# A change to a kernel

A Trainium2 kernel in raw Bass. Each change is traced through the code before it is run; then its result is given, and at the end why.

## The inputs

The reference program's inputs, by name, type and shape:

~~~text
dense_ctx: float32 [1024, 16]
ids: int32 [1024, 39]
tbl_0: float32 [12500, 16]
tbl_1: float32 [125000, 16]
tbl_2: float32 [1250, 16]
tbl_3: float32 [12500, 16]
tbl_4: float32 [12500, 16]
tbl_5: float32 [125000, 16]
tbl_6: float32 [12500, 16]
tbl_7: float32 [1250, 16]
tbl_8: float32 [1000, 16]
tbl_9: float32 [12500, 16]
tbl_10: float32 [125000, 16]
tbl_11: float32 [1250, 16]
tbl_12: float32 [12500, 16]
tbl_13: float32 [1250, 16]
tbl_14: float32 [125000, 16]
tbl_15: float32 [1000, 16]
tbl_16: float32 [12500, 16]
tbl_17: float32 [1250, 16]
tbl_18: float32 [1000, 16]
tbl_19: float32 [1000, 16]
tbl_20: float32 [1250, 16]
tbl_21: float32 [1000, 16]
tbl_22: float32 [1250, 16]
tbl_23: float32 [1000, 16]
tbl_24: float32 [125000, 16]
tbl_25: float32 [125000, 16]
tbl_26: float32 [1000, 16]
tbl_27: float32 [125000, 16]
tbl_28: float32 [125000, 16]
tbl_29: float32 [12500, 16]
tbl_30: float32 [1250, 16]
tbl_31: float32 [12500, 16]
tbl_32: float32 [1000, 16]
tbl_33: float32 [1000, 16]
tbl_34: float32 [12500, 16]
tbl_35: float32 [1250, 16]
tbl_36: float32 [125000, 16]
tbl_37: float32 [1250, 16]
tbl_38: float32 [1000, 16]
W_top1: float32 [272, 512]
b_top1: float32 [512]
W_top2: float32 [512, 256]
b_top2: float32 [256]
W_top3: float32 [256, 1]
L0_rec_W0: float32 [1521, 128]
L0_rec_W1: float32 [4992, 128]
~~~

## The kernel

This version passes the check below. Lines that stand in the diff are not repeated here, as marked.

~~~python
from contextlib import ExitStack
import numpy as np
# ... lines 3 to 8 stand in the diff
ALU = mybir.AluOpType
ACT = mybir.ActivationFunctionType
P = 128
BATCH = 1024
NF = 39
D = 16
NO = 128
ND = 16
H1, H2 = 512, 256
# ... lines 18 to 108 stand in the diff
        def bank(name, *shape):
# ... lines 110 to 123 stand in the diff
        b1_sb = sb("b1_sb", [P, MLP1])
# ... lines 125 to 149 stand in the diff
            return slice(at, at + len(groups) * GB), slice(groups[0] * GB, (groups[-1] + 1) * GB)
        ids_loaded = [sem(f"ids_loaded{i}") for i in range(2)]
# ... lines 152 to 172 stand in the diff
        prod_done = sem("prod_done")
        prod_ready = sem("prod_ready")
        l2_done = sem("l2_done")
        outs_ready = sem("outs_ready")
        mlp_done = sem("mlp_done")
# ... lines 178 to 211 stand in the diff
                sp.dma_start(out[batch, :].rearrange("b a -> a b"), y[0:1, batch]).then_inc(stored, 16)
# ... lines 213 to 267 stand in the diff
                    g = 2 * half + i
                    for q in range(STRIPS):
                        r = slice(64 * q, 64 * q + 64)
                        last = nc.tensor.matmul(prod_ps[:, q, i * OWNERS * NM:(i + 1) * OWNERS * NM],
                                                x1t[r, s % 2, g, :],
                                                xb[r, s % 2, g, :, :].rearrange("p b m -> p (b m)"),
                                                start=True, stop=True)
                last.then_inc(prod_done, 1)
# ... lines 276 to 287 stand in the diff
                if end == NF:
# ... lines 289 to 302 stand in the diff
                    for layer in range(2):
                        at = WT1_AT + layer * H1 + i * P
                        last = nc.tensor.matmul(bank_ps, weights[:, at:at + P], outs[:, layer, cols],
                                                start=False, stop=layer == 1)
                elif i < MLP1 + MLP2:
                    for j in range(MLP1):
                        at = WT2_AT + j * H2 + (i - MLP1) * P
                        last = nc.tensor.matmul(bank_ps, weights[:, at:at + P], h1[:, j, cols],
                                                start=j == 0, stop=j == MLP1 - 1)
                else:
                    for j in range(MLP2):
                        last = nc.tensor.matmul(bank_ps[0:1, :], wt3_sb[:, j:j + 1], h2[:, j, cols],
# ... lines 315 to 366 stand in the diff
            multiply_layers(end, 1)
            top_layers(3, 3)
            layer2(GROUPS - 1, 0, 13)
            top_layers(3, 4)
            layer2(GROUPS - 1, 13, 26)
            top_layers(3, 5)
            layer2(GROUPS - 1, 26, NF)
            top_layers(3, 6)
            for i in range(MLP):
# ... lines 376 to 404 stand in the diff
                act.wait_ge(prod_done, 2 * s + half + 1)
                if s % GROUP == 0 and half == 0 and g >= 2:
                    act.wait_ge(l2_done, g - 1)
                b = s % GROUP * STEP + half * (STEP // 2)
                nc.scalar.copy(prod[:, g % 2, :, b:b + STEP // 2].rearrange("p m (q b) -> p m q b", q=STRIPS),
                               prod_ps[:, :, 0:2 * OWNERS * NM].rearrange("p q (b m) -> p m q b", m=NM)
                               ).then_inc(prod_ready, 1)
            def copy_outs(g):
                at = slice(g % 2 * GB, (g % 2 + 1) * GB)
                if g in (2, 4, 6):
                    act.wait_ge(mlp_done, MLP * (g // 2 - 1) + MLP1)
                nc.scalar.copy(outs[:, 0, at], prod[:, g % 2, NF, :])
                act.wait_ge(l2_done, g + 1)
# ... lines 418 to 425 stand in the diff
                    j = i - MLP1
                    last = nc.scalar.activation(h2[:, j, cols], bank_ps, ACT.Relu, bias=b2_sb[:, j:j + 1])
                else:
# ... lines 429 to 459 stand in the diff
            copy_prod(end, 1)
            for i in range(3, MLP - 1):
                end_top(3, i)
            copy_outs(GROUPS - 1)
            end_top(3, MLP - 1)
            for i in range(MLP):
# ... lines 466 to 534 stand in the diff
    nc = bacc.Bacc("TRN2", target_bir_lowering=False, num_devices=1)
    arrays = {}
    def given(name, a):
        name = "in_" + name
        arrays[name] = np.ascontiguousarray(a)
# ... lines 540 to 563 stand in the diff
            given("wt1", wt1[:2 * NO]), given("wt1d", wt1[2 * NO:]), given("wt2", inputs["W_top2"]),
# ... lines 565 to 572 stand in the diff
~~~

## The check

Each version is built for the chip and then run in the instruction-level simulator with its race detector on. The run must end, and the outputs must be finite and agree with the reference within bounds. A version can fail by a data race, a semaphore race, a deadlock, NaN or inf, wrong values, a read of memory that it has not written, or a refusal by the build. The simulator fills memory that was never written with NaN and refuses most reads of bytes that still belong to an earlier tile.

## Change 1, to the kernel above

~~~diff
--- before.py
+++ after.py
@@ -3,6 +3,7 @@
 import concourse.bass as bass
 from concourse import mybir
 F32 = mybir.dt.float32
+F32R = mybir.dt.float32r
 BF16 = mybir.dt.bfloat16
 I32 = mybir.dt.int32
 U32 = mybir.dt.uint32
@@ -18,91 +19,46 @@
 STEP = 32
 STEPS = BATCH // STEP
 COLS = STEP * D
-QUADS = 4
-SLOTS = 10
 GROUP = 4
 GROUPS = STEPS // GROUP
 GB = GROUP * STEP
 BLOCKS = COLS // P
 STRIPS = 2
 OWNERS = 4
+MAIN, EXTRA = 36, 3
+SLOTS = MAIN * STEP // P
+GATHERS = EXTRA + GROUP * SLOTS
+EMBS = 6
 NM = NF + 1
-PRODUCTS = NF * (NF + 1) // 2
-CHUNKS = -(-PRODUCTS // P)
-SMALL_AT = 2
-SMALL = 16
-FULL = [c for c in range(CHUNKS) if c != SMALL_AT]
-SMALL_ROWS = slice(32, 64)
-SMALL_FIELDS = [(32 + i) % NF for i in range(SMALL)]
-FREE_ROWS = 38, 42
-TOP = 2 * SLOTS
-UPPER, LOWER = (0, 3, 5), (1, 4, 6)
-ZS = 4
-PICKS = 1 + CHUNKS
-RING = 7
-EMBS = 3
+AGAIN_P = 96
+ROWS = NM + AGAIN_P * SLOTS // STEP
+SCRATCH = 4
+BANDS = 3
+CHUNKS = 7
+K = NM * BANDS
+PIECES = ((0,), (1, 2), (3, 4), (5, 6))
+SPLIT = 3
+SPLIT_CHUNKS = sum(len(p) for p in PIECES[:SPLIT])
+NP = len(PIECES)
+ZS = 3
+SHARES = ((0, 32), (32, 40))
 WT1_AT = 0
 WT2_AT = 2 * H1
 WTD_AT = WT2_AT + H1 // P * H2
 WEIGHTS = WTD_AT + H1
 MLP1, MLP2 = H1 // P, H2 // P
 MLP = MLP1 + MLP2 + 1
-L2_FIELDS = (5, 6, 2)
+L2_FIELDS = (4, 5, 4)
 L2_STEP = sum(L2_FIELDS)
 TOPS = [((0, 1), 12), ((2, 3), 20), ((4, 5), 28), ((6,), None), ((7,), None)]
-def pair_rows():
-    fields = np.full(P, -1)
-    fields[0:32] = np.arange(32)
-    fields[32:32 + SMALL] = SMALL_FIELDS
-    free = np.flatnonzero(fields < 0)
-    fields[free] = ([TOP - 1 - i % TOP for i in range(FREE_ROWS[0])] +
-                    [TOP + i % (NF - TOP) for i in range(FREE_ROWS[1])])
-    rows = [np.flatnonzero(fields == m) for m in range(NF)]
-    room = {(m, part): len(rows[m]) * len(part) for m in range(NF) for part in (UPPER, LOWER)}
-    room |= {(m, (SMALL_AT,)): 1 for m in SMALL_FIELDS}
-    taken = {place: [] for place in room}
-    def places(pair):
-        for m, p in {pair, pair[::-1]}:
-            yield m, UPPER if p < TOP else LOWER
-            if m in SMALL_FIELDS:
-                yield m, (SMALL_AT,)
-    def put(pair, seen):
-        for place in sorted(places(pair)):
-            if place in seen:
-                continue
-            seen.add(place)
-            if len(taken[place]) < room[place]:
-                taken[place].append(pair)
-                return True
-            for other in list(taken[place]):
-                if put(other, seen):
-                    taken[place].remove(other)
-                    taken[place].append(pair)
-                    return True
-        return False
-    for m in range(NF):
-        for p in range(m, NF):
-            assert put((m, p), set())
-    products = []
-    for (m, part), pairs in taken.items():
-        spots = [(row, c) for row in rows[m] for c in part]
-        if part == (SMALL_AT,):
-            spots = [(32 + SMALL_FIELDS.index(m), SMALL_AT)]
-        products += [(row, c, m, pair[1] if pair[0] == m else pair[0]) for (row, c), pair in zip(spots, pairs)]
-    return fields, products
+TOP_BLOCKS = (3, 2, 1, 1)
 def constants():
-    fields, products = pair_rows()
-    def part_rows(field):
-        return [32 * (field // SLOTS) + part * SLOTS + field % SLOTS for part in range(3)]
-    select = np.zeros((P, 1 + CHUNKS, P), np.float32)
-    for row in range(P):
-        select[part_rows(fields[row]), 0, row] = 1
-    for row, c, m, p in products:
-        select[part_rows(p), 1 + c, row] = 1
+    pick = np.zeros((P, NM), np.float32)
+    pick[BANDS * np.arange(NM), np.arange(NM)] = 1
     own = np.zeros((STRIPS, OWNERS, D, OWNERS), np.float32)
     own[:, range(OWNERS), :, range(OWNERS)] = 1
-    return select, own.reshape(P, OWNERS), np.eye(P, dtype=np.float32)
-def build(nc, ids, tables, dense, w0a, w0b, w1, wt1, wt1d, wt2, wt3, b1, b2, select_d, own_d, eye_d, out):
+    return np.eye(P, dtype=np.float32), pick, own.reshape(P, OWNERS)
+def build(nc, ids, tables, dense, w0a, w0b, w1, wt1, wt1d, wt2, wt3, b1, b2, eye_d, pick_d, own_d, x_d, out):
     with ExitStack() as ctx:
         def sb(name, shape, dt=F32):
             return ctx.enter_context(nc.sbuf_tensor(name, shape, dt))
@@ -110,14 +66,16 @@
             return ctx.enter_context(nc.psum_tensor(name, [P, *shape], F32))
         def sem(name):
             return ctx.enter_context(nc.semaphore(name))
-        idx = sb("idx", [P, 1 + STEPS, SLOTS], I32)
-        rows_at = sb("rows_at", [P, STEPS, SLOTS], I32)
-        select_f = sb("select_f", [P, 1 + CHUNKS, P])
-        select = sb("select", [P, 1 + CHUNKS, P], BF16)
+        idx = sb("idx", [P, 1 + GROUPS, GATHERS], I32)
+        rows_at = sb("rows_at", [P, GROUPS, GATHERS], I32)
         own = sb("own", [P, OWNERS])
         eye = sb("eye", [P, P])
+        pick = sb("pick", [P, NM])
+        zero = sb("zero", [STEP, D])
         ws_a = sb("ws_a", [P, CHUNKS, NO])
         ws_b = sb("ws_b", [P, CHUNKS, NO])
+        ws_h = sb("ws_h", [P, CHUNKS, NO], F32R)
+        ws_l = sb("ws_l", [P, CHUNKS, NO], F32R)
         w1_sb = sb("w1_sb", [P, NF, NO])
         weights = sb("weights", [P, WEIGHTS])
         wt3_sb = sb("wt3_sb", [P, MLP2])
@@ -125,25 +83,24 @@
         b2_sb = sb("b2_sb", [P, MLP2])
         dense_sb = sb("dense_sb", [P, BATCH])
         emb = sb("emb", [P, EMBS, SLOTS, D])
-        rest = sb("rest", [P, D, SLOTS])
-        parts = sb("parts", [P, D, 32], BF16)
-        x3 = sb("x3", [P, 2, COLS], BF16)
-        first = sb("first", [P, 2, COLS])
-        products = sb("products", [P, RING, COLS])
+        extra = sb("extra", [P, 2, EXTRA, D])
+        first = sb("first", [P, ZS, COLS])
+        z = sb("z", [P, ZS, CHUNKS, COLS])
+        high = sb("high", [P, SPLIT_CHUNKS, COLS], F32R)
+        low = sb("low", [P, SPLIT_CHUNKS, COLS], F32R)
         xb = sb("xb", [P, 2, BLOCKS, OWNERS, NM])
+        x1 = sb("x1", [P, 2, COLS])
         x1t = sb("x1t", [P, 2, BLOCKS, NO])
         prod = sb("prod", [P, 2, NM, GB])
         outs = sb("outs", [P, 2, 2 * GB])
         h1 = sb("h1", [P, MLP1, 2 * GB])
         h2 = sb("h2", [P, MLP2, 2 * GB])
         y = sb("y", [1, BATCH])
-        z_ps = [bank(f"z_ps{i}", COLS) for i in range(ZS)]
-        x1t_ps = bank("x1t_ps", COLS)
-        l2_ps = bank("l2_ps", COLS)
+        x1_ps = [bank(f"x1_ps{i}", COLS) for i in range(2)]
+        x_ps = bank("x_ps", BLOCKS * NM)
         prod_ps = bank("prod_ps", STRIPS, 512)
-        x_ps = prod_ps[:, 0, 2 * OWNERS * NM:2 * OWNERS * NM + BLOCKS * NM]
-        def top_bank(u, i):
-            return l2_ps[:, 2 * GB:4 * GB] if TOPS[u][1] else z_ps[(MLP * u + i) % 2][:, 0:GB]
+        l2_ps = bank("l2_ps", 512)
+        mlp_ps = [bank(f"mlp_ps{i}", 512) for i in range(2)]
         def top_columns(u):
             groups = TOPS[u][0]
             at = groups[0] % 2 * GB
@@ -152,21 +109,21 @@
         ids_ready = sem("ids_ready")
         ws_loaded = sem("ws_loaded")
         consts_loaded = sem("consts_loaded")
+        w1_loaded = sem("w1_loaded")
         weights_loaded = sem("weights_loaded")
         zeroed = sem("zeroed")
-        selects_ready = sem("selects_ready")
+        zeros_written = sem("zeros_written")
         ws_ready = sem("ws_ready")
         gathered = [sem(f"gathered{i}") for i in range(EMBS)]
-        hi_ready = sem("hi_ready")
-        rest_ready = sem("rest_ready")
-        mid_ready = sem("mid_ready")
-        lo_ready = sem("lo_ready")
-        turned = sem("turned")
-        first_picked = sem("first_picked")
-        first_ready = sem("first_ready")
-        picked = sem("picked")
+        extra_gathered = [sem(f"extra_gathered{i}") for i in range(2)]
+        written = sem("written")
+        loaded = [[sem(f"loaded{i}_{j}") for j in range(NP)] for i in range(ZS)]
         made = sem("made")
+        split_high = sem("split_high")
+        split_low = sem("split_low")
         used = sem("used")
+        x1_ready = sem("x1_ready")
+        x1_turned = sem("x1_turned")
         x1t_ready = sem("x1t_ready")
         x_turned = sem("x_turned")
         xb_ready = sem("xb_ready")
@@ -178,34 +135,92 @@
         mlp_copied = sem("mlp_copied")
         stored = sem("stored")
         CONSTS = 3
-        WEIGHT_LOADS = 8
-        def z_bank(c):
-            return z_ps[(1 + c) % ZS]
-        def top_layers_in(s):
-            return next((u for u, (_, at) in enumerate(TOPS) if at == s), None)
+        WRITES = 3
+        W1_LOADS, W1_FIELDS = 4, 10
+        WEIGHT_LOADS = 7
+        def chunks_of(piece):
+            return slice(PIECES[piece][0], PIECES[piece][-1] + 1)
+        def loads_of(piece):
+            return len(SHARES) * (2 if piece == 0 else 1)
         def layer2_in(s):
             return s // GROUP - 1 if s % GROUP and s > GROUP else None
+        def top_blocks_in(s):
+            for u, (_, at) in enumerate(TOPS):
+                if at is not None and at <= s < at + len(TOP_BLOCKS):
+                    begin = sum(TOP_BLOCKS[:s - at])
+                    return u, range(begin, begin + TOP_BLOCKS[s - at])
+            return None, range(0)
         block = ctx.enter_context(nc.Block())
         @block.sync
         def _(sp):
-            sp.dma_start(idx[:, 0:1 + GROUP, :], ids[:, 0:1 + GROUP, :]).then_inc(ids_loaded[0], 16)
-            sp.dma_start(select_f[:, :, :], select_d).then_inc(consts_loaded, 16)
+            def write(s):
+                at = s % SCRATCH
+                main = emb[:, s % EMBS, :, :].rearrange("p j d -> p (j d)")
+                sp.wait_ge(gathered[s % EMBS], 16 * SLOTS * (s // EMBS + 1))
+                sp.dma_start(x_d[at, 0:MAIN, :].rearrange("f (a e) -> (f a e)", e=D).rearrange("(p e) -> p e", p=P),
+                             main).then_inc(written, 16)
+                sp.dma_start(x_d[at, NM:ROWS, :].rearrange("f e -> (f e)").rearrange("(p e) -> p e", p=AGAIN_P),
+                             main[0:AGAIN_P, :]).then_inc(written, 16)
+                g = s // GROUP
+                sp.wait_ge(extra_gathered[g % 2], 16 * EXTRA * (g // 2 + 1))
+                p = s % GROUP * STEP
+                sp.dma_start(x_d[at, MAIN:NF, :].rearrange("k (b e) -> b k e", e=D),
+                             extra[p:p + STEP, g % 2, :, :]).then_inc(written, 16)
+            def load_rows(s, out, share, band, begin, count):
+                f0, f1 = share
+                base = x_d[s % SCRATCH, f0 + begin:f0 + begin + 1, :]
+                rows = bass.AP(base.tensor, base.offset,
+                               [[COLS, f1 - f0], [band * COLS, BANDS], [1, count * COLS]])
+                sp.dma_start(out[BANDS * f0:BANDS * f1, :].rearrange("(f q) e -> f q e", q=BANDS), rows
+                             ).then_inc(loaded[s % ZS][0 if band == 0 else piece_of(begin)], 16)
+            def piece_of(c):
+                return next(i for i, p in enumerate(PIECES) if c in p)
+            def load(s):
+                sp.wait_ge(written, 16 * WRITES * (s + 1))
+                if s == 0:
+                    sp.wait_ge(zeros_written, 16 * SCRATCH)
+                if s >= ZS:
+                    sp.wait_ge(used, NP * (s - ZS + 1))
+                    sp.wait_ge(x_turned, s - ZS + 1)
+                for share in SHARES:
+                    load_rows(s, first[:, s % ZS, :], share, 0, 0, 1)
+                for piece, chunks in enumerate(PIECES):
+                    for share in SHARES:
+                        load_rows(s, z[:, s % ZS, chunks_of(piece), :].rearrange("p c e -> p (c e)"), share, CHUNKS,
+                                  chunks[0], len(chunks))
+            sp.dma_start(idx[:, 0:2, :], ids[:, 0:2, :]).then_inc(ids_loaded[0], 16)
             sp.dma_start(eye[:, :], eye_d).then_inc(consts_loaded, 16)
+            sp.dma_start(pick[:, :], pick_d).then_inc(consts_loaded, 16)
             sp.dma_start(own[:, :], own_d).then_inc(consts_loaded, 16)
             sp.dma_start(ws_a[:, :, :], w0a).then_inc(ws_loaded, 16)
             sp.dma_start(ws_b[:, :, :], w0b).then_inc(ws_loaded, 16)
-            sp.dma_start(idx[:, 1 + GROUP:, :], ids[:, 1 + GROUP:, :]).then_inc(ids_loaded[1], 16)
-            sp.wait_ge(hi_ready, 2)
-            sp.dma_start(w1_sb[:, :, :], w1.rearrange("(m n) o -> n m o", n=NO)).then_inc(weights_loaded, 16)
-            sp.dma_start(weights[:, WT1_AT:WT2_AT].rearrange("p (c h) -> p c h", h=H1),
-                         wt1.rearrange("(c p) h -> p c h", p=P)).then_inc(weights_loaded, 16)
-            sp.dma_start(weights[:, WT2_AT:WTD_AT].rearrange("p (c h) -> p c h", h=H2),
-                         wt2.rearrange("(c p) h -> p c h", p=P)).then_inc(weights_loaded, 16)
-            sp.dma_start(weights[0:ND, WTD_AT:WEIGHTS], wt1d).then_inc(weights_loaded, 16)
-            sp.dma_start(wt3_sb[:, :], wt3).then_inc(weights_loaded, 16)
-            sp.dma_start(b1_sb[:, :], b1).then_inc(weights_loaded, 16)
-            sp.dma_start(b2_sb[:, :], b2).then_inc(weights_loaded, 16)
-            sp.dma_start(dense_sb[0:ND, :], dense).then_inc(weights_loaded, 16)
+            sp.dma_start(idx[:, 2:, :], ids[:, 2:, :]).then_inc(ids_loaded[1], 16)
+            sp.wait_ge(zeroed, 1)
+            for i in range(SCRATCH):
+                sp.dma_start(x_d[i, NF, :].rearrange("(b e) -> b e", e=D), zero[:, :]).then_inc(zeros_written, 16)
+            for s in range(STEPS):
+                if s >= SCRATCH:
+                    for piece in range(NP):
+                        old = s - SCRATCH
+                        sp.wait_ge(loaded[old % ZS][piece], 16 * loads_of(piece) * (old // ZS + 1))
+                write(s)
+                load(s)
+                if s < W1_LOADS:
+                    m = slice(s * W1_FIELDS, min((s + 1) * W1_FIELDS, NF))
+                    sp.dma_start(w1_sb[:, m, :], w1.rearrange("(m n) o -> n m o", n=NO)[:, m, :]
+                                 ).then_inc(w1_loaded, 16)
+                if s == W1_LOADS:
+                    sp.dma_start(weights[:, WT1_AT:WT2_AT].rearrange("p (c h) -> p c h", h=H1),
+                                 wt1.rearrange("(c p) h -> p c h", p=P)).then_inc(weights_loaded, 16)
+                    sp.dma_start(b1_sb[:, :], b1).then_inc(weights_loaded, 16)
+                    sp.dma_start(b2_sb[:, :], b2).then_inc(weights_loaded, 16)
+                if s == W1_LOADS + 1:
+                    sp.dma_start(weights[:, WT2_AT:WTD_AT].rearrange("p (c h) -> p c h", h=H2),
+                                 wt2.rearrange("(c p) h -> p c h", p=P)).then_inc(weights_loaded, 16)
+                    sp.dma_start(wt3_sb[:, :], wt3).then_inc(weights_loaded, 16)
+                if s == W1_LOADS + 2:
+                    sp.dma_start(weights[0:ND, WTD_AT:WEIGHTS], wt1d).then_inc(weights_loaded, 16)
+                    sp.dma_start(dense_sb[0:ND, :], dense).then_inc(weights_loaded, 16)
             for u in range(len(TOPS)):
                 batch = top_columns(u)[1]
                 sp.wait_ge(mlp_copied, MLP * (u + 1))
@@ -213,55 +228,64 @@
             sp.wait_ge(stored, 16 * len(TOPS))
         @block.gpsimd
         def _(pool):
-            for s in range(STEPS):
-                if s == 0:
-                    pool.wait_ge(ids_ready, 1)
-                    pool.wait_ge(zeroed, 1)
-                if s == GROUP:
-                    pool.wait_ge(ids_ready, 2)
-                if s >= EMBS:
-                    pool.wait_ge(rest_ready, s - EMBS + 1)
-                for j in range(SLOTS):
-                    rows = P if j < SLOTS - 1 else P - 32
+            for g in range(GROUPS):
+                pool.wait_ge(ids_ready, min(g + 1, 2))
+                if g >= 2:
+                    pool.wait_ge(written, 16 * WRITES * GROUP * (g - 1))
+                for k in range(EXTRA):
                     pool.indirect_dma_start(
-                        emb[0:rows, s % EMBS, j, :], None, tables,
-                        bass.IndirectOffsetOnAxis(ap=rows_at[0:rows, s, j:j + 1].bitcast(U32), axis=0),
-                    ).then_inc(gathered[s % EMBS], 16)
+                        extra[:, g % 2, k, :], None, tables,
+                        bass.IndirectOffsetOnAxis(ap=rows_at[:, g, k:k + 1].bitcast(U32), axis=0),
+                    ).then_inc(extra_gathered[g % 2], 16)
+                for s in range(GROUP * g, GROUP * (g + 1)):
+                    if s >= EMBS:
+                        pool.wait_ge(written, 16 * WRITES * (s - EMBS + 1))
+                    for j in range(SLOTS):
+                        at = EXTRA + s % GROUP * SLOTS + j
+                        pool.indirect_dma_start(
+                            emb[:, s % EMBS, j, :], None, tables,
+                            bass.IndirectOffsetOnAxis(ap=rows_at[:, g, at:at + 1].bitcast(U32), axis=0),
+                        ).then_inc(gathered[s % EMBS], 16)
         @block.tensor
         def _(pe):
-            def pick_first(s):
-                pe.wait_ge(turned, s + 1)
-                nc.tensor.matmul(z_bank(-1)[:, :], select[:, 0, :], x3[:, s % 2, :],
-                                 start=True, stop=True).then_inc(first_picked, 1)
-            def pick(s, c):
-                half = slice(0, 64) if c in UPPER else slice(64, P) if c in LOWER else slice(0, P)
-                to = SMALL_ROWS if c == SMALL_AT else slice(0, P)
-                nc.tensor.matmul(z_bank(c)[to, :], select[half, 1 + c, to], x3[half, s % 2, :],
-                                 start=True, stop=True).then_inc(picked, 1)
-            def wait_made(s, c):
-                pe.wait_ge(made, CHUNKS * s + c + 1)
-            def layer1(s, c):
-                n, rows = CHUNKS * s + c, SMALL_ROWS if c == SMALL_AT else slice(0, P)
-                wait_made(s, c)
-                if c == 0 and s:
-                    pe.wait_ge(x1t_ready, s)
+            def layer1(s, piece):
+                out_ps = x1_ps[s % 2]
+                if piece == 0 and s >= 2:
+                    pe.wait_ge(x1t_ready, s - 1)
+                if piece < SPLIT:
+                    pe.wait_ge(split_low, SPLIT * s + piece + 1)
+                else:
+                    pe.wait_ge(made, NP * s + piece + 1)
+                for c in PIECES[piece]:
+                    start, stop = c == 0, c == CHUNKS - 1
+                    if piece < SPLIT:
+                        nc.tensor.matmul(out_ps[:, :], ws_h[0:K, c, :], high[0:K, c, :], start=start, stop=False)
+                        nc.tensor.matmul(out_ps[:, :], ws_l[0:K, c, :], high[0:K, c, :], start=False, stop=False)
+                        last = nc.tensor.matmul(out_ps[:, :], ws_h[0:K, c, :], low[0:K, c, :], start=False, stop=stop)
+                    else:
+                        last = nc.tensor.matmul(out_ps[:, :], ws_a[0:K, c, :], z[0:K, s % ZS, c, :],
+                                                start=start, stop=stop)
+                last.then_inc(used, 1)
+            def turn_x1(s):
+                pe.wait_ge(x1_ready, s + 1)
                 for g in range(BLOCKS):
-                    last = nc.tensor.matmul(x1t_ps[:, g * P:(g + 1) * P], products[rows, n % RING, g * P:(g + 1) * P],
-                                            ws_a[rows, c, :], start=c == g == 0, stop=c == CHUNKS - 1,
-                                            skip_group_check=True)
-                last.then_inc(used, 1)
+                    last = nc.tensor.transpose(x1_ps[s % 2][:, g * P:(g + 1) * P], x1[:, s % 2, g * P:(g + 1) * P],
+                                               eye[:, :])
+                last.then_inc(x1_turned, 1)
             def turn_x(s):
-                pe.wait_ge(first_ready, s + 1)
-                if s:
-                    pe.wait_ge(prod_ready, 2 * s)
+                pe.wait_ge(made, NP * s + 1)
+                if s:
+                    pe.wait_ge(xb_ready, s)
                 for g in range(BLOCKS):
-                    last = nc.tensor.transpose(x_ps[:, g * NM:(g + 1) * NM], first[0:NM, s % 2, g * P:(g + 1) * P],
-                                               eye[0:NM, 0:NM])
+                    last = nc.tensor.matmul(x_ps[:, g * NM:(g + 1) * NM], first[0:K, s % ZS, g * P:(g + 1) * P],
+                                            pick[0:K, :], start=True, stop=True)
                 last.then_inc(x_turned, 1)
             def multiply_layers(s, half):
                 if half == 0:
                     pe.wait_ge(x1t_ready, s + 1)
                     pe.wait_ge(xb_ready, s + 1)
+                    if s:
+                        pe.wait_ge(prod_ready, 2 * s)
                 else:
                     pe.wait_ge(prod_ready, 2 * s + 1)
                 for i in range(2):
@@ -276,12 +300,10 @@
             def layer2(g, begin, end):
                 if begin == 0:
                     if g == 0:
-                        pe.wait_ge(weights_loaded, 16 * WEIGHT_LOADS)
+                        pe.wait_ge(w1_loaded, 16 * W1_LOADS)
                     pe.wait_ge(prod_ready, 2 * GROUP * (g + 1))
                     if g:
                         pe.wait_ge(outs_ready, g)
-                    if g in (2, 4, 6):
-                        pe.wait_ge(mlp_copied, MLP * (g // 2))
                 for m in range(begin, end):
                     last = nc.tensor.matmul(l2_ps[:, 0:GB], w1_sb[:, m, :], prod[:, g % 2, m, :],
                                             start=m == 0, stop=m == NF - 1)
@@ -289,14 +311,16 @@
                     last.then_inc(l2_done, 1)
             def top_layers(u, i):
                 cols, batch = top_columns(u)
-                bank_ps = top_bank(u, i)
+                n = MLP * u + i
+                bank_ps = mlp_ps[n % 2][:, 0:cols.stop - cols.start]
+                if n == 0:
+                    pe.wait_ge(weights_loaded, 16 * WEIGHT_LOADS)
                 if i == 0:
                     pe.wait_ge(outs_ready, TOPS[u][0][-1] + 1)
-                if TOPS[u][1]:
-                    if i:
-                        pe.wait_ge(mlp_copied, MLP * u + i)
-                else:
-                    pe.wait_ge(mlp_copied, MLP * u + i - (i not in (MLP1, MLP - 1)))
+                if i in (MLP1, MLP - 1):
+                    pe.wait_ge(mlp_copied, n)
+                elif n >= 2:
+                    pe.wait_ge(mlp_copied, n - 1)
                 if i < MLP1:
                     nc.tensor.matmul(bank_ps, weights[0:ND, WTD_AT + i * P:WTD_AT + (i + 1) * P],
                                      dense_sb[0:ND, batch], start=True, stop=False)
@@ -315,52 +339,34 @@
                                                 start=j == 0, stop=j == MLP2 - 1)
                 last.then_inc(mlp_done, 1)
             def fill(s, i):
-                if layer2_in(s) is not None and i < len(L2_FIELDS):
+                if layer2_in(s) is not None:
                     at = L2_STEP * (s % GROUP - 1) + sum(L2_FIELDS[:i])
                     layer2(layer2_in(s), at, at + L2_FIELDS[i])
-                if top_layers_in(s) is not None:
-                    top_layers(top_layers_in(s), i)
-            def keep_busy(n):
-                for i in range(n):
-                    nc.tensor.matmul(x1t_ps[:, :], select[:, 0, :],
-                                     select[:, 0:4, :].rearrange("p c r -> p (c r)"), start=True, stop=True)
+                u, blocks = top_blocks_in(s)
+                if i < len(blocks):
+                    top_layers(u, blocks[i])
             pe.wait_ge(consts_loaded, 16 * CONSTS)
-            pe.wait_ge(selects_ready, 1)
-            keep_busy(24)
+            for i in range(96):
+                nc.tensor.matmul(x1_ps[0][:, 0:P], eye[:, :], eye[:, :], start=True, stop=True)
+            pe.wait_ge(ws_ready, 3)
             for s in range(STEPS):
-                pick_first(s)
-                pick(s, 0)
-                pick(s, 1)
-                pick(s, 2)
-                if s == 0:
-                    pe.wait_ge(ws_ready, 1)
+                if s:
+                    turn_x1(s - 1)
                 fill(s, 0)
-                wait_made(s, 0)
-                pick(s, 3)
-                pick(s, 4)
-                fill(s, 1)
-                fill(s, 2)
                 if s:
                     multiply_layers(s - 1, 0)
-                wait_made(s, 2)
-                pick(s, 5)
-                pick(s, 6)
                 layer1(s, 0)
-                fill(s, 3)
+                turn_x(s)
                 if s:
                     multiply_layers(s - 1, 1)
                 layer1(s, 1)
-                fill(s, 4)
+                fill(s, 1)
                 layer1(s, 2)
-                fill(s, 5)
+                fill(s, 2)
                 layer1(s, 3)
-                turn_x(s)
-                layer1(s, 4)
-                fill(s, 6)
-                layer1(s, 5)
-                layer1(s, 6)
             end = STEPS - 1
             top_layers(3, 0)
+            turn_x1(end)
             top_layers(3, 1)
             multiply_layers(end, 0)
             top_layers(3, 2)
@@ -376,29 +382,22 @@
                 top_layers(4, i)
         @block.scalar
         def _(act):
-            def part_high(s):
-                act.wait_ge(gathered[s % EMBS], 16 * SLOTS * (s // EMBS + 1))
-                if s:
-                    act.wait_ge(turned, s)
-                else:
-                    act.wait_ge(zeroed, 2)
-                nc.scalar.copy(parts[:, :, 0:SLOTS], emb[:, s % EMBS, :, :].rearrange("p j d -> p d j")
-                               ).then_inc(hi_ready, 1)
-            def part_mid(s):
-                act.wait_ge(rest_ready, s + 1)
-                nc.scalar.copy(parts[:, :, SLOTS:2 * SLOTS], rest[:, :, :]).then_inc(mid_ready, 1)
-            def copy_first(s):
-                act.wait_ge(first_picked, s + 1)
+            def round_high(s, piece):
+                act.wait_ge(made, NP * s + piece + 1)
+                if s:
+                    act.wait_ge(used, NP * (s - 1) + piece + 1)
+                at = chunks_of(piece)
+                nc.scalar.copy(high[0:K, at, :], z[0:K, s % ZS, at, :]).then_inc(split_high, 1)
+            def copy_x1(s):
+                act.wait_ge(used, NP * (s + 1))
                 if s >= 2:
-                    act.wait_ge(made, CHUNKS * (s - 1))
-                    act.wait_ge(x_turned, s - 1)
-                nc.scalar.copy(first[:, s % 2, :].rearrange("p (b d) -> p b d", d=D),
-                               z_bank(-1)[:, :].rearrange("p (d b) -> p b d", d=D)).then_inc(first_ready, 1)
+                    act.wait_ge(x1_turned, s - 1)
+                nc.scalar.copy(x1[:, s % 2, :], x1_ps[s % 2][:, :]).then_inc(x1_ready, 1)
             def copy_x1t(s):
-                act.wait_ge(used, CHUNKS * (s + 1))
+                act.wait_ge(x1_turned, s + 1)
                 if s >= 2:
                     act.wait_ge(prod_done, 2 * (s - 1))
-                nc.scalar.copy(x1t[:, s % 2, :, :].rearrange("p g n -> p (g n)"), x1t_ps[:, :]
+                nc.scalar.copy(x1t[:, s % 2, :, :].rearrange("p g n -> p (g n)"), x1_ps[s % 2][:, :]
                                ).then_inc(x1t_ready, 1)
             def copy_prod(s, half):
                 g = s // GROUP
@@ -418,8 +417,9 @@
                 nc.scalar.copy(outs[:, 1, at], l2_ps[:, 0:GB]).then_inc(outs_ready, 1)
             def end_top(u, i):
                 cols, batch = top_columns(u)
-                bank_ps = top_bank(u, i)
-                act.wait_ge(mlp_done, MLP * u + i + 1)
+                n = MLP * u + i
+                bank_ps = mlp_ps[n % 2][:, 0:cols.stop - cols.start]
+                act.wait_ge(mlp_done, n + 1)
                 if i < MLP1:
                     last = nc.scalar.activation(h1[:, i, cols], bank_ps, ACT.Relu, bias=b1_sb[:, i:i + 1])
                 elif i < MLP1 + MLP2:
@@ -429,31 +429,33 @@
                     last = nc.scalar.copy(y[0:1, batch], bank_ps[0:1, :])
                 last.then_inc(mlp_copied, 1)
             def end_fill(s, i):
-                if top_layers_in(s) is not None:
-                    end_top(top_layers_in(s), i)
+                u, blocks = top_blocks_in(s)
+                if i < len(blocks):
+                    end_top(u, blocks[i])
                 if i == len(L2_FIELDS) - 1 and layer2_in(s) is not None and s % GROUP == GROUP - 1:
                     copy_outs(layer2_in(s))
-            part_high(0)
-            part_mid(0)
+            act.wait_ge(ws_ready, 1)
+            nc.scalar.copy(ws_h[:, :, :], ws_a[:, :, :]).then_inc(ws_ready, 1)
             for s in range(STEPS):
-                copy_first(s)
+                if s:
+                    copy_x1(s - 1)
+                    copy_x1t(s - 1)
                 end_fill(s, 0)
+                round_high(s, 0)
+                if s:
+                    copy_prod(s - 1, 0)
+                round_high(s, 1)
+                if s:
+                    copy_prod(s - 1, 1)
+                round_high(s, 2)
                 end_fill(s, 1)
+                if SPLIT > 3:
+                    round_high(s, 3)
                 end_fill(s, 2)
-                if s:
-                    copy_prod(s - 1, 0)
-                end_fill(s, 3)
-                if s:
-                    copy_prod(s - 1, 1)
-                end_fill(s, 4)
-                end_fill(s, 5)
-                if s + 1 < STEPS:
-                    part_high(s + 1)
-                    part_mid(s + 1)
-                end_fill(s, 6)
-                copy_x1t(s)
             end = STEPS - 1
+            copy_x1(end)
             end_top(3, 0)
+            copy_x1t(end)
             end_top(3, 1)
             copy_prod(end, 0)
             end_top(3, 2)
@@ -466,69 +468,55 @@
                 end_top(4, i)
         @block.vector
         def _(dve):
-            def part_rest(s):
-                dve.wait_ge(hi_ready, s + 1)
-                nc.vector.tensor_tensor(rest[:, :, :], emb[:, s % EMBS, :, :].rearrange("p j d -> p d j"),
-                                        parts[:, :, 0:SLOTS], ALU.subtract).then_inc(rest_ready, 1)
-            def part_low(s):
-                dve.wait_ge(mid_ready, s + 1)
-                nc.vector.tensor_tensor(parts[:, :, 2 * SLOTS:3 * SLOTS], rest[:, :, :],
-                                        parts[:, :, SLOTS:2 * SLOTS], ALU.subtract).then_inc(lo_ready, 1)
-            def turn_parts(s):
-                dve.wait_ge(lo_ready, s + 1)
-                if s >= 2:
-                    dve.wait_ge(picked, CHUNKS * (s - 1))
-                nc.vector.transpose(x3[:, s % 2, :], parts[:, :, :].rearrange("p d k -> p (d k)")
-                                    ).then_inc(turned, 1)
-            def multiply_fields(s, c):
-                n = CHUNKS * s + c
-                dve.wait_ge(picked, n + 1)
-                if c == 0:
-                    dve.wait_ge(first_ready, s + 1)
-                if n >= RING:
-                    dve.wait_ge(used, n - RING + 1)
-                rows = SMALL_ROWS if c == SMALL_AT else slice(0, P)
-                nc.vector.tensor_tensor(products[rows, n % RING, :].rearrange("p (b d) -> p b d", d=D),
-                                        z_bank(c)[rows, :].rearrange("p (d b) -> p b d", d=D),
-                                        first[rows, s % 2, :].rearrange("p (b d) -> p b d", d=D),
+            def multiply_fields(s, piece):
+                at = chunks_of(piece)
+                n = len(PIECES[piece])
+                dve.wait_ge(loaded[s % ZS][piece], 16 * loads_of(piece) * (s // ZS + 1))
+                nc.vector.tensor_tensor(z[0:K, s % ZS, at, :], z[0:K, s % ZS, at, :],
+                                        first[0:K, s % ZS, :].unsqueeze(1).broadcast_to([K, n, COLS]),
                                         ALU.mult).then_inc(made, 1)
+            def take_low(s, piece):
+                at = chunks_of(piece)
+                dve.wait_ge(split_high, SPLIT * s + piece + 1)
+                nc.vector.tensor_tensor(low[0:K, at, :], z[0:K, s % ZS, at, :], high[0:K, at, :],
+                                        ALU.subtract).then_inc(split_low, 1)
             def spread_x(s):
                 dve.wait_ge(x_turned, s + 1)
                 if s >= 2:
                     dve.wait_ge(prod_done, 2 * (s - 1))
                 nc.vector.tensor_tensor(
                     xb[:, s % 2, :, :, 0:NF],
-                    x_ps.rearrange("p (g m) -> p g m", m=NM)[:, :, 0:NF].unsqueeze(2).broadcast_to(
+                    x_ps[:, :].rearrange("p (g m) -> p g m", m=NM)[:, :, 0:NF].unsqueeze(2).broadcast_to(
                         [P, BLOCKS, OWNERS, NF]),
                     own[:, :].unsqueeze(1).unsqueeze(3).broadcast_to([P, BLOCKS, OWNERS, NF]),
                     ALU.mult).then_inc(xb_ready, 1)
             def add_bases(begin, end):
                 nc.vector.tensor_tensor(rows_at[:, begin:end, :], idx[:, 1 + begin:1 + end, :],
-                                        idx[:, 0:1, :].broadcast_to([P, end - begin, SLOTS]),
+                                        idx[:, 0:1, :].broadcast_to([P, end - begin, GATHERS]),
                                         ALU.add).then_inc(ids_ready, 1)
-            nc.vector.memset(emb[96:128, :, SLOTS - 1, :], 0.0).then_inc(zeroed, 1)
+            nc.vector.memset(zero[:, :], 0.0).then_inc(zeroed, 1)
             dve.wait_ge(ids_loaded[0], 16)
-            add_bases(0, GROUP)
-            nc.vector.memset(parts[:, :, 3 * SLOTS:], 0.0).then_inc(zeroed, 1)
+            add_bases(0, 1)
+            dve.wait_ge(ids_loaded[1], 16)
+            add_bases(1, GROUPS)
             dve.wait_ge(consts_loaded, 16 * CONSTS)
-            nc.vector.tensor_copy(select[:, :, :], select_f[:, :, :]).then_inc(selects_ready, 1)
             for i in range(2):
-                last = nc.vector.tensor_copy(xb[:, i, :, :, NF], own[:, :].unsqueeze(1).broadcast_to([P, BLOCKS, OWNERS]))
+                nc.vector.tensor_copy(xb[:, i, :, :, NF], own[:, :].unsqueeze(1).broadcast_to([P, BLOCKS, OWNERS]))
             dve.wait_ge(ws_loaded, 32)
             nc.vector.tensor_tensor(ws_a[:, :, :], ws_a[:, :, :], ws_b[:, :, :], ALU.add).then_inc(ws_ready, 1)
-            dve.wait_ge(ids_loaded[1], 16)
-            add_bases(GROUP, STEPS)
-            def prepare(s):
-                part_rest(s)
-                part_low(s)
-                turn_parts(s)
-            prepare(0)
+            dve.wait_ge(ws_ready, 2)
+            nc.vector.tensor_tensor(ws_l[:, :, :], ws_a[:, :, :], ws_h[:, :, :], ALU.subtract).then_inc(ws_ready, 1)
             for s in range(STEPS):
-                for c in range(CHUNKS):
-                    multiply_fields(s, c)
-                if s + 1 < STEPS:
-                    prepare(s + 1)
+                multiply_fields(s, 0)
+                multiply_fields(s, 1)
+                take_low(s, 0)
+                multiply_fields(s, 2)
+                take_low(s, 1)
+                multiply_fields(s, 3)
                 spread_x(s)
+                take_low(s, 2)
+                if SPLIT > 3:
+                    take_low(s, 3)
 def kernel(**inputs):
     import concourse.bacc as bacc
     from concourse.bass_utils import run_bass_kernel_spmd
@@ -540,24 +528,31 @@
         return nc.dram_tensor(name, arrays[name].shape, mybir.dt.from_np(arrays[name].dtype),
                               kind="ExternalInput").ap()
     tables = [np.asarray(inputs[f"tbl_{f}"]) for f in range(NF)]
-    begins = np.cumsum([0] + [len(t) for t in tables])[:NF + 1]
-    begins[NF] = 0
+    begins = np.cumsum([0] + [len(t) for t in tables])[:NF]
     half, block, strip, owner = np.meshgrid(range(2), range(2), range(STRIPS), range(OWNERS), indexing="ij")
     place = (16 * half + 8 * strip + 4 * block + owner).reshape(STEP)
-    ids = np.zeros((BATCH, QUADS * SLOTS), np.int32)
-    ids[:, :NF] = np.asarray(inputs["ids"])
-    ids = ids.reshape(STEPS, STEP, QUADS, SLOTS)[:, place].transpose(2, 1, 0, 3)
-    bases = np.broadcast_to(begins.astype(np.int32).reshape(QUADS, 1, 1, SLOTS), (QUADS, STEP, 1, SLOTS))
-    ids = np.concatenate([bases, ids], axis=2).reshape(P, 1 + STEPS, SLOTS)
+    by_step = np.asarray(inputs["ids"]).reshape(STEPS, STEP, NF)[:, place]
+    def columns(extras, mains):
+        mains = mains.reshape(-1, GROUP, P, SLOTS).transpose(2, 0, 1, 3).reshape(P, -1, GROUP * SLOTS)
+        return np.concatenate([extras.transpose(1, 0, 2), mains], axis=2)
+    ids = columns(by_step[:, :, MAIN:].reshape(GROUPS, GB, EXTRA),
+                  by_step[:, :, :MAIN].transpose(0, 2, 1).reshape(GROUPS, GROUP, MAIN, STEP))
+    bases = columns(np.broadcast_to(begins[MAIN:], (1, GB, EXTRA)),
+                    np.broadcast_to(begins[:MAIN, None], (1, GROUP, MAIN, STEP)))
+    ids = np.concatenate([bases, ids], axis=1).astype(np.int32)
     w0 = np.asarray(inputs["L0_rec_W0"]).reshape(NF, NF, NO)
     w0a = np.zeros((P, CHUNKS, NO), np.float32)
     w0b = np.zeros((P, CHUNKS, NO), np.float32)
-    for row, c, m, p in pair_rows()[1]:
-        w0a[row, c] = w0[m, p]
-        if p != m:
-            w0b[row, c] = w0[p, m]
+    for f in range(NF):
+        for shift in range(CHUNKS * BANDS):
+            p = (f + shift) % NM
+            if p < NF and (2 * shift < NM or f < p):
+                row, c = BANDS * f + shift // CHUNKS, shift % CHUNKS
+                w0a[row, c] = w0[f, p]
+                if p != f:
+                    w0b[row, c] = w0[p, f]
     wt1 = np.asarray(inputs["W_top1"])
-    select, own, eye = constants()
+    eye, pick, own = constants()
     args = [given("ids", ids), given("tables", np.concatenate(tables)),
             given("dense", np.asarray(inputs["dense_ctx"]).T),
             given("w0a", w0a), given("w0b", w0b), given("w1", inputs["L0_rec_W1"]),
@@ -565,8 +560,9 @@
             given("wt3", np.asarray(inputs["W_top3"]).reshape(H2 // P, P).T),
             given("b1", np.asarray(inputs["b_top1"]).reshape(H1 // P, P).T),
             given("b2", np.asarray(inputs["b_top2"]).reshape(H2 // P, P).T),
-            given("select", select), given("own", own), given("eye", eye)]
+            given("eye", eye), given("pick", pick), given("own", own)]
+    rows = nc.dram_tensor("rows", (SCRATCH, ROWS, COLS), F32, kind="Internal").ap()
     out = nc.dram_tensor("out_y", (BATCH, 1), F32, kind="ExternalOutput").ap()
-    build(nc, *args, out)
+    build(nc, *args, rows, out)
     r = run_bass_kernel_spmd(nc, [arrays], core_ids=[0])
     return r.results[0]["out_y"]
~~~

### Trace

1. The diff in order.
- Constants: fields are now gathered flat as (field, sample). MAIN=36, EXTRA=3, SLOTS=36·32/128=9, GATHERS=3+36=39, ROWS=40+96·9/32=67, K=120.
- Buffers: `ws_h/ws_l/high/low` (F32R), `z`, `first`, `extra`, `x1`, `pick`, `zero`; DRAM scratch `rows` (4,67,512).
- PSUM: `x1_ps` ×2, `x_ps`, `prod_ps` (2 banks), `l2_ps`, `mlp_ps` ×2.
- Semaphores: `written`, `loaded[3][4]`, `zeros_written`, `split_high/low`, `x1_ready`, `x1_turned`, `w1_loaded`.
- Queues: sync stages through DRAM; gpsimd gathers per group; PE, ACT and DVE loops are reordered.
- Host: new id order and weights.

2. Space. SBUF per partition: indices 2652, small constants 784, four `ws` 14336, w1 19968, `weights` 10240, dense 4096, emb and extra 3840, first 6144, z 43008, high and low 20480, xb 5120, x1 and x1t 8192, prod 40960, the rest 12288. That is near 192 KB, more than 20 KB below about 208 KiB. PSUM is 2+1+2+1+2 = 8 banks if `x_ps` (640 bytes) occupies a bank; its placement is the allocator's, and no printed line shows it.

3. Host indices. `mains` is (group, step, field, sample) flattened to 128×9, so emb partition p slot j holds index 9p+j = 32f+b. `x_d[at, 0:MAIN, :]` has 18432 = 128·144 elements, matching. Rows 40..66 repeat fields 0..26 from 96 partitions (96·144 = 27·512). Rows 36..38 come from `extra[p:p + STEP, ...]`, with p = s%4·32, matching `reshape(GROUPS, GB, EXTRA)`. Row 39 is zero. Bases have the same layout, and `add_bases(0, 1)` needs only idx[:,0:2], the first load.

4. Are all pairs covered once? The load gives partition 3f+q chunk c the row f+7q+c, at most 39+14+6=59 < 67. Shift = 7q+c runs 0..20 modulo 40. Shifts below 20 give each unordered pair once; shift 20 gives it twice and `f < p` keeps one. The host writes `row, c = BANDS * f + shift // CHUNKS, shift % CHUNKS`, the same place. Pairs with the zero row get zero weight.

5. Destination pattern of the loads: `out[BANDS * f0:BANDS * f1, :].rearrange("(f q) e -> f q e", q=BANDS)`. Dim 0 steps three partitions and dim 1 steps one. The Trainium skill's DMA page warns that an SBUF-side pattern whose non-leading dim steps whole partitions builds and runs but takes the partition from dim 0 only, except through a shape register. Read that way, partitions 3f+1 and 3f+2 would never be written, and q=1,2 would land later in partition 3f's row. Under flat partition·row indexing, the pattern fills 0..95 and 96..119 completely. The page says the form is not refused in general (only the plain transposed form is). Which reading the simulator takes is not shown, so this stays open as the leading risk.

6. Is scratch ordered? `write(s)` makes 3 DMAs and `load(s)` waits `written >= 48(s+1)`; sync issues write(s+1) later, so every `written` count is exact. Overwriting slot s%4 needs load(s-4) finished: at s=4, `loaded[0][piece]` must reach 64 or 32. Load(3) already increments those same semaphores. However, load(3) waited `used >= 4`, and used(0) follows made(0), which followed loaded ≥ 64/32. The wait is already met by load(0), so no mixed increments decide it. Slot zeros are covered by `sp.wait_ge(zeros_written, 16 * SCRATCH)`.

7. Gathers. emb slot s%6 at s=6 waits `written >= 48`, after write(0) read it. Extra at g=2 waits 192, all of steps 0..3. Counts: 144 per emb use, 48 per extra use, equal to sync's waits. gpsimd issues steps 0..5 with no wait on `written` and the waits only look backward.

8. z and first reuse. Load(3) waits `used >= 4` and `x_turned >= 1`. Used for pieces 0..2 follows `split_low`, so the ACT and DVE reads of z are over; piece 3 follows made. At s=31 the values are 116 and 29, covering step 28. Piece 0 has 4 loads (first and z), as `loads_of` says; other pieces have 2.

9. F32R chain. `round_high(s,piece)` waits made 4s+piece+1 and used 4(s-1)+piece+1; `take_low` waits split_high 3s+piece+1; PE waits split_low 3s+piece+1. Each engine visits pieces in that order. `low` is overwritten only after split_high, hence after the previous PE read. ws_ready is 1 (DVE add), 2 (ACT copy), 3 (DVE subtract), and PE waits 3. Both matmul operands are F32R in the split passes and F32 in piece 3. High·high, low-weight and low-data terms are all added; only low·low is lost, which is small.

10. PSUM. layer1(s,0) starts its bank with `start = c == 0`; no other matmul enters `x1_ps[s % 2]` until chunk 6. copy_x1 waits used 4(s+1); turn_x1 waits x1_ready; copy_x1t waits x1_turned; layer1(s+2,0) waits x1t_ready s+1. Thus no two engines meet in a bank. `turn_x` waits xb_ready s before rewriting `x_ps`. Removing the prod wait there is balanced by `pe.wait_ge(prod_ready, 2 * s)` in multiply_layers. l2 has its own bank, so the removed mlp wait is not needed.

11. Cycles inside a middle step s=13. PE: turn_x1(12), fill 0 (L2 fields 0..3 of group 2, block 3), multiply(12,0), layer1(13,0), turn_x, multiply(12,1), layer1, fill 1 (block 4), layer1, fill 2, layer1. ACT: copy_x1, copy_x1t, end_top 3, round 0, copy_prod, round 1, copy_prod, round 2, end_top 4. Block 4 needs mlp_copied 4, from ACT's end_top 3 earlier. DVE's spread_x(13) needs turn_x(13), which needs low 0, since layer1(13,0) stands ahead of it on PE. Every wait points backward in this order.

12. Fills and tail. TOP_BLOCKS sum to 7; at s=12..15 blocks are 0–2, 3–4, 5, 6. copy_outs(2) at s=15 wants mlp_done 4, met. L2 runs 13 fields in each of three steps. Weight loads number 3+2+2=7 and w1 loads 4. In the tail, top(3,0) needs outs_ready 7, made at s=31; top(3,6) wants mlp_copied 27, given by end_top(3,5) ahead of copy_outs(7). copy_outs(7) wants l2_done 8, from layer2(7,26,39), before top(3,6). Nothing closes a loop.

13. Never-written reads. ws_a is fully loaded; z, first, high and low are read only at 0:K; xb column NF is set by the DVE copies before any multiply; scratch rows up to 59 are all written. These hold only if step 5's pattern fills every partition.

14. Weighing. No race, cycle or wrong count appears. The riskiest new access is DVE's read of `z[0:K, ...]` and `first[0:K, ...]`, closed by `dve.wait_ge(loaded[s % ZS][piece], ...)` if the split partition pattern is read flat. If it is read as the warned chip behaviour, partitions 3f+1 are unwritten and the failure is an unwritten read. Since the form is said to build, and Bass indexing is flat, a pass is the likelier forecast.

Verdict before the run: it passes the check (chance of passing: 66 in 100).

### Result

The version was refused by the build.

~~~text
AssertionError: Cannot rearrange SBTensorHandle or PSumTensorHandle across different partitions
  line 154, in build: @block.sync
  line 207, in _: load(s)
  line 186, in load: load_rows(s, first[:, s % ZS, :], share, 0, 0, 1)
  line 174, in load_rows: sp.dma_start(out[BANDS * f0:BANDS * f1, :].rearrange("(f q) e -> f q e", q=BANDS), rows
~~~

## Trying a fix

The message refuses to rearrange an SBUF handle across partitions. Its frames lead to the first `load_rows` call of `load(s)`, with `first[:, s % ZS, :]`. There the change views `out[BANDS * f0:BANDS * f1, :]` as `"(f q) e -> f q e"`, so 96 partitions would become 32 by 3 and dim 1 would step partitions. Step 5 singled out this view but expected it to build. Every `z` load goes through the same line. A repair needs destinations whose only partition dimension is dim 0. Putting field f of band q at partition `NM * q + f` makes each band a contiguous block, loaded by its own DMA. The host weights and `pick` must follow that order, and `loads_of` must count `BANDS` times as many DMAs. No other printed SBUF view splits its partitions.

~~~diff
--- before.py
+++ after.py
@@ -55,5 +55,5 @@
 def constants():
     pick = np.zeros((P, NM), np.float32)
-    pick[BANDS * np.arange(NM), np.arange(NM)] = 1
+    pick[np.arange(NM), np.arange(NM)] = 1
     own = np.zeros((STRIPS, OWNERS, D, OWNERS), np.float32)
     own[:, range(OWNERS), :, range(OWNERS)] = 1
@@ -142,5 +142,5 @@
             return slice(PIECES[piece][0], PIECES[piece][-1] + 1)
         def loads_of(piece):
-            return len(SHARES) * (2 if piece == 0 else 1)
+            return BANDS * len(SHARES) * (2 if piece == 0 else 1)
         def layer2_in(s):
             return s // GROUP - 1 if s % GROUP and s > GROUP else None
@@ -169,9 +169,10 @@
             def load_rows(s, out, share, band, begin, count):
                 f0, f1 = share
-                base = x_d[s % SCRATCH, f0 + begin:f0 + begin + 1, :]
-                rows = bass.AP(base.tensor, base.offset,
-                               [[COLS, f1 - f0], [band * COLS, BANDS], [1, count * COLS]])
-                sp.dma_start(out[BANDS * f0:BANDS * f1, :].rearrange("(f q) e -> f q e", q=BANDS), rows
-                             ).then_inc(loaded[s % ZS][0 if band == 0 else piece_of(begin)], 16)
+                for q in range(BANDS):
+                    at, to = f0 + begin + q * band, q * NM
+                    base = x_d[s % SCRATCH, at:at + 1, :]
+                    rows = bass.AP(base.tensor, base.offset, [[COLS, f1 - f0], [1, count * COLS]])
+                    sp.dma_start(out[to + f0:to + f1, :], rows
+                                 ).then_inc(loaded[s % ZS][0 if band == 0 else piece_of(begin)], 16)
             def piece_of(c):
                 return next(i for i, p in enumerate(PIECES) if c in p)
@@ -548,5 +549,5 @@
             p = (f + shift) % NM
             if p < NF and (2 * shift < NM or f < p):
-                row, c = BANDS * f + shift // CHUNKS, shift % CHUNKS
+                row, c = NM * (shift // CHUNKS) + f, shift % CHUNKS
                 w0a[row, c] = w0[f, p]
                 if p != f:
~~~

Each destination is now a plain partition slice; the bands fill 0 to 39, 40 to 79 and 80 to 119, exactly `K`. Source rows still end at 59. `first` holds field f in every band, and `pick` takes band 0. Piece 0 now counts 12 loads and the others 6, so its semaphore ends at 2112. The remaining risk is a later refusal or race that this stop hid, most likely in the F32R operands or the placement of `x_ps`. Chance of passing: 72 in 100.

The patched version passed the check.

The run confirms that plain partition slices are accepted and that the new layout agrees across `load_rows`, `pick` and the host weights; it was not run on a chip. The patch cures the fault for the check. It gives up one DMA per share for all bands: 30 loads a step, not 10. No hunk was tested alone. "its semaphore ends at 2112" holds for ring slots 0 and 1; slot 2 ends at 1920.

## Why change 1 failed

The deciding rule is the builder's own: its `rearrange` refuses to turn the partition axis of an `SBTensorHandle` or `PSumTensorHandle` into two axes. The Trainium skill's SBUF page gives a rule that fits it, that a compute engine takes an operand's partitions from dim 0 alone, and points to the DMA form of that rule, which step 5 quotes. Before the change no row bands were loaded from DRAM scratch; PE matmuls with `select` placed the fields, so no printed SBUF view split its partitions.

On a chip. The build refuses this version, so no program exists and nothing reaches a chip.

The trace in hindsight. Step 5 went wrong. It quoted the right rearrange and the right warning, then weighed only two readings at run time, flat or dim 0 only. It took "builds and runs", with only the plain transposed form refused, as settling the build; that sentence speaks of neuron-cc, while this assertion comes from the builder's own `rearrange`. Step 14 then leaned on "Bass indexing is flat", which says nothing of what the builder's `rearrange` accepts.

The printed code hinted at it: the printed on-chip rearranges keep `p` whole, as in `"p j d -> p (j d)"` and `"p c e -> p (c e)"`, while the other printed splits of a leading axis, as in `"(m n) o -> n m o"`, are on DRAM. Refusal deserved to be a third branch. Step 13's condition rested on the same open point.

The SBUF sum of step 2 recounts to 192108 bytes. The load counts of steps 6 and 8 are right for the failing version; the patched version has three times as many loads and takes its waits from `loads_of`. Its pass showed no second fault.

To carry over. When a change rearranges an SBUF or PSUM tensor, check that the partition axis stays one whole axis; on an `SBTensorHandle` or `PSumTensorHandle`, splitting it as `"(f q) e -> f q e"` is refused by the builder. For a DMA the blocking belongs in the DRAM-side pattern or in separate DMAs.
